# A change to a kernel

A Trainium2 kernel in raw Bass for eight cores. Each change is traced through the code before it is run; then its result is given, and at the end why.

## The inputs

From the reference program:

~~~python
kernel_name = 'mk_seq_preln_d1_jaxref_4096_1f4364'
def setup_inputs(seed: int = 0):
    np.random.seed(seed)
    _w = jnp.asarray
    def _L0_attn_setup():
        import jax, jax.numpy as jnp
        import numpy as np
        BLOCK_H = 32
        BLOCK_W = 32
        N_FEAT = 4096
        K_FEAT = 4096
        key = jax.random.key(seed)
        k1, k2, k3 = jax.random.split(key, 3)
        data = jax.random.normal(k1, (4, 1024, K_FEAT), dtype=jnp.float32)
        weight = jax.random.normal(k2, (N_FEAT, K_FEAT), dtype=jnp.float32) * 0.02
        nb, kb = (N_FEAT // BLOCK_H, K_FEAT // BLOCK_W)
        block_pattern = jax.random.randint(k3, (nb, kb), 0, 2, dtype=jnp.int32)
        mask = jnp.repeat(jnp.repeat(block_pattern, BLOCK_H, axis=0), BLOCK_W, axis=1)
        return {'data': data, 'weight': weight, 'mask': mask}
    _L0_attn_in = _L0_attn_setup()
    def _L0_ffn_setup():
        import jax, jax.numpy as jnp
        import numpy as np
        R = 16
        NUM_EXPERTS = 8
        TOP_K = 2
        LORA_ALPHA = 32
        SCALING = LORA_ALPHA / R
        key = jax.random.key(seed)
        ks = jax.random.split(key, 6)
        d_in, d_out = (4096, 4096)
        x = jax.random.normal(ks[0], (4, 2048, d_in), dtype=jnp.float32)
        W_base = jax.random.normal(ks[1], (d_out, d_in), dtype=jnp.float32) * 0.02
        b_base = jax.random.normal(ks[2], (d_out,), dtype=jnp.float32) * 0.02
        W_router = jax.random.normal(ks[3], (NUM_EXPERTS, d_in), dtype=jnp.float32) * 0.01
        A = jax.random.normal(ks[4], (NUM_EXPERTS, R, d_in), dtype=jnp.float32) * 0.02
        B = jax.random.normal(ks[5], (NUM_EXPERTS, d_out, R), dtype=jnp.float32) * 0.02
        return {'x': x, 'W_base': W_base, 'b_base': b_base, 'W_router': W_router, 'A': A, 'B': B}
    _L0_ffn_in = _L0_ffn_setup()
    _d = {
        "L0_attn_data": _L0_attn_in["data"],
        "L0_attn_weight": _L0_attn_in["weight"],
        "L0_attn_mask": _L0_attn_in["mask"],
        "L0_ffn_W_base": _L0_ffn_in["W_base"],
        "L0_ffn_b_base": _L0_ffn_in["b_base"],
        "L0_ffn_W_router": _L0_ffn_in["W_router"],
        "L0_ffn_A": _L0_ffn_in["A"],
        "L0_ffn_B": _L0_ffn_in["B"],
    }
    _x0 = _d["L0_attn_data"]
    _d["L0_attn_data"] = jax.random.normal(jax.random.fold_in(jax.random.key(seed), 1), (2, 4096, 4096), dtype=_x0.dtype)
    del _x0
    return _d
~~~

## The kernel

This version passes the check below.

~~~python
import numpy as np
import ml_dtypes
import concourse.bass as bass
import concourse.mybir as mybir
from concourse.bass_utils import run_bass_kernel_spmd
F32 = mybir.dt.float32
BF16 = mybir.dt.bfloat16
I32 = mybir.dt.int32
AF = mybir.ActivationFunctionType
ALU = mybir.AluOpType
AX = mybir.AxisListType
D = 4096
NT = 32
T = 1024
TC = T + 2
PC = 342
N_CORES = 8
NWB = 4
NXC = 16
NST = 4
def build_core_program():
    nc = bass.Bass("TRN2", target_bir_lowering=False, dynamic_dma_scratch_size=16384)
    xt_in = nc.dram_tensor("xt_in", [NT, 128, T], F32, kind="ExternalInput").ap()
    w1_in = nc.dram_tensor("w1_in", [NT, 128, D], F32, kind="ExternalInput").ap()
    mk_in = nc.dram_tensor("mk_in", [NT, 128, D], I32, kind="ExternalInput").ap()
    w2_in = nc.dram_tensor("w2_in", [NT, 128, D], F32, kind="ExternalInput").ap()
    a_in = nc.dram_tensor("a_in", [128, D], F32, kind="ExternalInput").ap()
    b_in = nc.dram_tensor("b_in", [128, D], F32, kind="ExternalInput").ap()
    cst_in = nc.dram_tensor("cst_in", [128, 580], F32, kind="ExternalInput").ap()
    yt_out = nc.dram_tensor("yt_out", [NT, 128, T], F32, kind="ExternalOutput").ap()
    from contextlib import ExitStack
    with ExitStack() as ctx:
        e = ctx.enter_context
        X = e(nc.sbuf_tensor([128, NT, TC], BF16))
        X1 = e(nc.sbuf_tensor([128, NT, TC], BF16))
        W = e(nc.sbuf_tensor([128, NWB, D], BF16))
        MK = e(nc.sbuf_tensor([128, 2, D], BF16))
        ms = e(nc.sbuf_tensor([128, 2, 128], BF16))
        mb = e(nc.sbuf_tensor([128, 2, 128], BF16))
        rbc = e(nc.sbuf_tensor([128, TC], F32))
        nbc = e(nc.sbuf_tensor([128, TC], F32))
        tt_ = e(nc.sbuf_tensor([128, TC], F32))
        uu_ = e(nc.sbuf_tensor([128, TC], F32))
        sq = e(nc.sbuf_tensor([128, 2, T], BF16))
        cst = e(nc.sbuf_tensor([128, 580], F32))
        wrs = e(nc.sbuf_tensor([128, NT, 32], BF16))
        onesb = e(nc.sbuf_tensor([128, 128], BF16))
        onesf = e(nc.sbuf_tensor([128, 128], F32))
        idb = e(nc.sbuf_tensor([128, 128], BF16))
        bdb = e(nc.sbuf_tensor([128, 128], BF16))
        pickb = e(nc.sbuf_tensor([128, 16], BF16))
        q32 = e(nc.sbuf_tensor([128, 16], F32))
        qr = e(nc.sbuf_tensor([128, 16], F32))
        q3 = e(nc.sbuf_tensor([128, 48], BF16))
        r3b = e(nc.sbuf_tensor([128, 128], BF16))
        eps = e(nc.sbuf_tensor([128, 1], F32))
        wsum = e(nc.sbuf_tensor([128, 8], F32))
        crb = e(nc.sbuf_tensor([128, 8], F32))
        ltok = e(nc.sbuf_tensor([128, 80], F32))
        tok = e(nc.sbuf_tensor([128, 64], F32))
        rt = e(nc.sbuf_tensor([128, 10, 64], F32))
        psl = [e(nc.psum_tensor(f"pslot{i}", [128, 1536], F32)) for i in range(2)]
        pS = e(nc.psum_tensor("pstat", [128, 512], F32))
        pM = e(nc.psum_tensor("pmisc", [128, 512], F32))
        x1flat = X1[:].rearrange("p a c -> p (a c)")
        xflat = X[:].rearrange("p a c -> p (a c)")
        ln2f = xflat[:, 0:8192].bitcast(F32)
        ln1f = x1flat[:, 16 * TC:16 * TC + 1024].bitcast(F32)
        ssb = [ln1f[:, 0:512], ln2f[:, 0:512]]
        bdf, idf = cst[:, 0:128], cst[:, 128:256]
        sel, pick = cst[:, 256:276], cst[:, 276:292]
        bias, wr32 = cst[:, 292:324], cst[:, 324:580]
        bp = xflat[:, 8192:8192 + D]
        hw = xflat[:, 12288:12288 + TC]
        cexp = xflat[:, 13824:13824 + T]
        yst = [xflat[:, 16384 + 2048 * i:16384 + 2048 * (i + 1)].bitcast(F32) for i in range(NST)]
        mean_t = tok[:, 0:8]
        rstd_t = q32[:, 0:8]
        nmr_t = q32[:, 8:16]
        var_t = tok[:, 24:32]
        sd_t = tok[:, 32:40]
        m2_t = tok[:, 40:48]
        mx_t = tok[:, 48:56]
        sc_t = tok[:, 56:64]
        sCst = e(nc.semaphore("consts_landed"))
        sX = [e(nc.semaphore(f"x_chunk{c}_landed")) for c in range(NXC)]
        sM = [e(nc.semaphore(f"mask_slot{i}_landed")) for i in range(2)]
        sW = [e(nc.semaphore(f"weight_slot{i}_landed")) for i in range(NWB)]
        sMh = [e(nc.semaphore(f"mask_tile1_half{h}_landed")) for h in range(2)]
        sWq = [[e(nc.semaphore(f"weight_tile{n}_quarter{q}_landed")) for q in range(4)] for n in (1, 2)]
        sBp = e(nc.semaphore("lora_b_landed"))
        sIni = e(nc.semaphore("vector_constants_ready"))
        sDv = e(nc.semaphore("vector_own_chain"))
        sRed = e(nc.semaphore("mask_tile_summed"))
        sBd = e(nc.semaphore("mask_blocks_summed"))
        sMk = e(nc.semaphore("weight_tile_masked"))
        sMq = e(nc.semaphore("weight_quarter_masked"))
        sSq = e(nc.semaphore("x_squares_ready"))
        sS1 = e(nc.semaphore("x_stats_matmuls_done"))
        sSc = e(nc.semaphore("stats_copied"))
        sLt = e(nc.semaphore("stats_turned"))
        sVr = e(nc.semaphore("variance_ready"))
        sSd = e(nc.semaphore("deviation_ready"))
        sSp = e(nc.semaphore("factors_split"))
        sFl = e(nc.semaphore("factors_flipped"))
        sRt = e(nc.semaphore("factor_rows_ready"))
        sBc = e(nc.semaphore("broadcast_matmuls_done"))
        sCa = e(nc.semaphore("broadcast_copied"))
        sP = e(nc.semaphore("first_product_tile_done"))
        sEv = e(nc.semaphore("first_product_psum_free"))
        sX1 = e(nc.semaphore("x1_tile_ready"))
        sQ1 = e(nc.semaphore("x1_squares_ready"))
        sS2 = e(nc.semaphore("x1_stats_matmuls_done"))
        sA = e(nc.semaphore("lora_a_done"))
        sAe = e(nc.semaphore("lora_a_psum_free"))
        sDf = e(nc.semaphore("router_difference_ready"))
        sEx = e(nc.semaphore("router_exp_ready"))
        sCx = e(nc.semaphore("combine_spread"))
        sCm = e(nc.semaphore("combine_turned"))
        sHw = e(nc.semaphore("lora_hw_ready"))
        sF = e(nc.semaphore("second_product_tile_done"))
        sFe = e(nc.semaphore("second_product_psum_free"))
        sY = e(nc.semaphore("out_tile_ready"))
        sSt = [e(nc.semaphore(f"out_slot{i}_stored")) for i in range(NST)]
        def piece(slot, c):
            return psl[slot][:, 512 * c:512 * c + PC]
        def pieces3(slot):
            return psl[slot][:].rearrange("p (b c) -> p b c", c=512)[:, :, 0:PC]
        def as3(ap):
            return ap.rearrange("p (b c) -> p b c", c=PC)
        def colsum(slot):
            return psl[slot][:, 1024 + 340:1024 + 341]
        def w_landed(i):
            return 16 * (i // NWB + (0 if i % NWB in (1, 2) else 1))
        def mask_landed(n):
            return 16 * (n // 2 + (0 if n % 2 == 1 else 1))
        def prog_sync(y):
            y.dma_start(cst[:], cst_in).then_inc(sCst, 16)
            for n in range(NT - 1):
                y.wait_ge(sY, n + 1)
                y.dma_start(yt_out[n], yst[n % NST][:, 0:T]).then_inc(sSt[n % NST], 16)
            last = NT - 1
            for i, (lo, hi) in enumerate(((684, 1024), (0, 342), (342, 684))):
                y.wait_ge(sY, last + 1 + i)
                y.dma_start(yt_out[last][:, lo:hi], yst[last % NST][:, lo:hi]).then_inc(sSt[last % NST], 16)
            for i in range(NST):
                y.wait_ge(sSt[i], 16 * (NT // NST + (2 if i == last % NST else 0)))
        def prog_pool(g):
            def load_mask(n):
                if n >= 2:
                    g.wait_ge(sRed, n - 1)
                g.dma_start(MK[:, n % 2, :], mk_in[n], max_dma_last_dim=8192).then_inc(sM[n % 2], 16)
            def load_w1(n):
                if n >= NWB:
                    g.wait_ge(sP, n - NWB + 1)
                g.dma_start(W[:, n % NWB, :], w1_in[n], max_dma_last_dim=8192).then_inc(sW[n % NWB], 16)
            def load_x(c):
                g.dma_start(X[:, 2 * c:2 * c + 2, 0:T], xt_in[2 * c:2 * c + 2].rearrange("a p t -> p a t"),
                            max_dma_last_dim=8192).then_inc(sX[c], 16)
            load_mask(0)
            load_w1(0)
            for c in range(NXC):
                load_x(c)
            for n in (1, 2):
                if n == 1:
                    for h in range(2):
                        half = slice(2048 * h, 2048 * (h + 1))
                        g.dma_start(MK[:, 1, half], mk_in[1, :, half], max_dma_last_dim=8192).then_inc(sMh[h], 16)
                else:
                    load_mask(n)
                for q in range(4):
                    g.dma_start(W[:, n, 1024 * q:1024 * (q + 1)], w1_in[n, :, 1024 * q:1024 * (q + 1)],
                                max_dma_last_dim=8192).then_inc(sWq[n - 1][q], 16)
            for n in range(3, NT):
                load_mask(n)
                load_w1(n)
            g.wait_ge(sP, NT - NWB + 1)
            g.dma_start(W[:, NT % NWB, :], a_in, max_dma_last_dim=8192).then_inc(sW[NT % NWB], 16)
            for n in range(NT):
                i = NT + 1 + n
                if i - NWB < NT:
                    g.wait_ge(sP, i - NWB + 1)
                elif i - NWB == NT:
                    g.wait_ge(sA, 1)
                else:
                    g.wait_ge(sF, i - NWB - NT)
                g.dma_start(W[:, i % NWB, :], w2_in[n], max_dma_last_dim=8192).then_inc(sW[i % NWB], 16)
                if n == 2:
                    g.wait_ge(sP, NT)
                    g.dma_start(bp, b_in, max_dma_last_dim=8192).then_inc(sBp, 16)
        def prog_scalar(a):
            for kt in range(NT):
                a.wait_ge(sX[kt // 2], 16)
                if kt >= 2:
                    a.wait_ge(sS1, kt - 1)
                a.activation(sq[:, kt % 2, :], X[:, kt, 0:T], AF.Square).then_inc(sSq, 1)
            def sums_out(r):
                a.activation(ssb[r], pS[:], AF.Copy).then_inc(sSc, 1)
            def deviation(r):
                a.wait_ge(sVr, r + 1)
                a.activation(sd_t, var_t, AF.Sqrt, bias=eps[:]).then_inc(sSd, 1)
            def copy_factors(r):
                for i, (bc, bank) in enumerate(((rbc, pS), (rbc, pM), (nbc, pS), (nbc, pM))):
                    a.wait_ge(sBc, 4 * r + i + 1)
                    a.activation(bc[:, 512 * (i % 2):512 * (i % 2 + 1)], bank[:], AF.Copy).then_inc(sCa, 1)
            a.wait_ge(sS1, NT)
            sums_out(0)
            deviation(0)
            copy_factors(0)
            for n in range(NT):
                a.wait_ge(sX1, n + 1)
                if n < 2:
                    a.wait_ge(sS1, NT)
                else:
                    a.wait_ge(sS2, 2 * (n // 2))
                a.activation(sq[:, n % 2, :], X1[:, n, 0:T], AF.Square).then_inc(sQ1, 1)
            a.wait_ge(sS2, NT)
            sums_out(1)
            deviation(1)
            a.wait_ge(sDf, 1)
            a.activation(rt[:, 5, :], rt[:, 4, :], AF.Exp).then_inc(sEx, 1)
            copy_factors(1)
        def prog_vector(v):
            dv = 0
            def own(ins):
                nonlocal dv
                ins.then_inc(sDv, 1)
                dv += 1
                v.wait_ge(sDv, dv)
            def reduce_mask(n):
                m = MK[:, n % 2, :]
                v.wait_ge(sM[n % 2], mask_landed(n))
                own(v.tensor_tensor(m[:, 0:2048], m[:, 0:2048], m[:, 2048:4096], op=ALU.add))
                own(v.tensor_tensor(m[:, 0:1024], m[:, 0:1024], m[:, 1024:2048], op=ALU.add))
                own(v.tensor_tensor(m[:, 0:512], m[:, 0:512], m[:, 512:1024], op=ALU.add))
                own(v.tensor_tensor(m[:, 0:256], m[:, 0:256], m[:, 256:512], op=ALU.add))
                if n >= 2:
                    v.wait_ge(sBd, n - 1)
                v.tensor_tensor(ms[:, n % 2, :], m[:, 0:128], m[:, 128:256], op=ALU.add).then_inc(sRed, 1)
            def reduce_half(h):
                m = MK[:, 1, 2048 * h:2048 * (h + 1)]
                v.wait_ge(sMh[h], 16)
                own(v.tensor_tensor(m[:, 0:1024], m[:, 0:1024], m[:, 1024:2048], op=ALU.add))
                own(v.tensor_tensor(m[:, 0:512], m[:, 0:512], m[:, 512:1024], op=ALU.add))
                own(v.tensor_tensor(m[:, 0:256], m[:, 0:256], m[:, 256:512], op=ALU.add))
                own(v.tensor_tensor(m[:, 0:128], m[:, 0:128], m[:, 128:256], op=ALU.add))
            def compare_quarters(n):
                v.wait_ge(sBd, n + 1)
                if n == 2:
                    v.wait_ge(sMk, 1)
                own(v.tensor_single_scalar(mb[:, n % 2, :], (psl[1][:, 1024:1152] if n == 1 else pM[:, 0:128]),
                                           0.0, op=ALU.is_gt))
            def mask_quarters(n, quarters):
                mbn = mb[:, n % 2, :].rearrange("p (k j) -> p k j", j=4)
                for q in quarters:
                    v.wait_ge(sWq[n - 1][q], 16)
                    w4 = W[:, n, 1024 * q:1024 * (q + 1)].rearrange("p (k r j) -> p k r j", k=8, j=4)
                    v.tensor_tensor(w4, w4, mbn[:, 8 * q:8 * (q + 1)].unsqueeze(2).broadcast_to([128, 8, 32, 4]),
                                    op=ALU.mult).then_inc(sMq, 1)
            def mask_weights(n):
                v.wait_ge(sBd, n + 1)
                if n in (3, 4):
                    v.wait_ge(sMq, 4 * (n - 2))
                elif n >= 5:
                    v.wait_ge(sMk, n - 3)
                own(v.tensor_single_scalar(mb[:, n % 2, :], pM[:, 0:128], 0.0, op=ALU.is_gt))
                v.wait_ge(sW[n % NWB], w_landed(n))
                w4 = W[:, n % NWB, :].rearrange("p (k r j) -> p k r j", k=NT, j=4)
                v.tensor_tensor(w4, w4,
                                mb[:, n % 2, :].rearrange("p (k j) -> p k j", j=4).unsqueeze(2)
                                .broadcast_to([128, NT, 32, 4]),
                                op=ALU.mult).then_inc(sMk, 1)
            def variance(r):
                v.wait_ge(sLt, r + 1)
                if r == 1:
                    own(v.tensor_copy(crb[:], pM[:, 128:136]))
                own(v.tensor_copy(ltok[:], pM[:, 0:80]))
                lt3 = ltok[:].rearrange("p (t c) -> p t c", c=10)
                own(v.tensor_copy(mean_t, lt3[:, :, 8]))
                own(v.tensor_tensor(m2_t, mean_t, mean_t, op=ALU.mult))
                v.tensor_tensor(var_t, lt3[:, :, 9], m2_t, op=ALU.subtract).then_inc(sVr, 1)
            def factors(r):
                v.wait_ge(sSd, r + 1)
                own(v.reciprocal(rstd_t, sd_t))
                own(v.scalar_tensor_tensor(nmr_t, mean_t, -1.0, rstd_t, op0=ALU.mult, op1=ALU.mult))
                own(v.tensor_copy(q3[:, 0:16], q32[:]))
                own(v.tensor_tensor(qr[:], q32[:], q3[:, 0:16], op=ALU.subtract))
                own(v.tensor_copy(q3[:, 16:32], qr[:]))
                own(v.tensor_tensor(qr[:], qr[:], q3[:, 16:32], op=ALU.subtract))
                v.tensor_copy(q3[:, 32:48], qr[:]).then_inc(sSp, 1)
            def factor_rows(r):
                v.wait_ge(sFl, r + 1)
                v.tensor_copy(r3b[0:48, :], pM[0:48, 256:384]).then_inc(sRt, 1)
            def evict1_psum(n):
                slot = n % 2
                v.wait_ge(sP, n + 1)
                if n >= 1:
                    v.wait_ge(sX1, n)
                own(v.scalar_tensor_tensor(uu_[:, 0:T], nbc[:, 0:T], colsum(slot), X[:, n, 0:T],
                                           op0=ALU.mult, op1=ALU.add))
                v.tensor_tensor(as3(tt_[:]), pieces3(slot), as3(rbc[:]), op=ALU.mult).then_inc(sEv, 1)
            def evict1_sum(n):
                v.wait_ge(sEv, n + 1)
                v.tensor_tensor(X1[:, n, 0:T], tt_[:, 0:T], uu_[:, 0:T], op=ALU.add).then_inc(sX1, 1)
            v.memset(onesf[:], 1.0)
            v.memset(onesb[:], 1.0)
            v.memset(wrs[:], 1.0)
            v.memset(eps[:], 1e-5)
            v.memset(rbc[:], 0.0)
            v.memset(X[:, :, T:TC], 1.0)
            own(v.memset(X1[:, :, T:TC], 1.0))
            v.wait_ge(sCst, 16)
            v.tensor_copy(bdb[:], bdf).then_inc(sIni, 1)
            v.tensor_copy(idb[:], idf)
            v.tensor_copy(pickb[:], pick)
            own(v.tensor_copy(wrs[:, :, 0:8], wr32.rearrange("p (k c) -> p k c", c=8)))
            v.tensor_reduce(wsum[:], wrs[:, :, 0:8].rearrange("p k c -> p c k"), axis=AX.X,
                            op=ALU.add).then_inc(sIni, 1)
            reduce_mask(0)
            mask_weights(0)
            reduce_half(0)
            variance(0)
            reduce_half(1)
            v.tensor_tensor(ms[:, 1, :], MK[:, 1, 0:128], MK[:, 1, 2048:2176], op=ALU.add).then_inc(sRed, 1)
            compare_quarters(1)
            mask_quarters(1, (0,))
            factors(0)
            mask_quarters(1, (1, 2, 3))
            factor_rows(0)
            v.wait_ge(sCa, 4)
            evict1_psum(0)
            reduce_mask(2)
            compare_quarters(2)
            mask_quarters(2, (0, 1, 2, 3))
            evict1_sum(0)
            evict1_psum(1)
            evict1_sum(1)
            reduce_mask(3)
            for n in range(2, NT + 1):
                if n >= 3:
                    evict1_psum(n - 1)
                    evict1_sum(n - 1)
                if n + 1 < NT:
                    mask_weights(n + 1)
                if n + 2 < NT:
                    reduce_mask(n + 2)
            variance(1)
            factors(1)
            lt3 = ltok[:].rearrange("p (t c) -> p t c", c=10)
            def r3(i):
                return rt[:, i, :].rearrange("p (t c) -> p t c", c=8)
            def over_e(ap):
                return ap.unsqueeze(2).broadcast_to([128, 8, 8])
            own(v.tensor_tensor(r3(0), crb[:].unsqueeze(1).broadcast_to([128, 8, 8]), over_e(mean_t), op=ALU.mult))
            own(v.tensor_tensor(r3(1), lt3[:, :, 0:8], r3(0), op=ALU.subtract))
            own(v.tensor_tensor(r3(2), r3(1), over_e(rstd_t), op=ALU.mult))
            own(v.tensor_reduce(mx_t, r3(2), axis=AX.X, op=ALU.max))
            v.tensor_tensor(r3(4), r3(2), over_e(mx_t), op=ALU.subtract).then_inc(sDf, 1)
            own(v.tensor_tensor(r3(3), r3(2), over_e(mx_t), op=ALU.is_equal))
            own(v.scalar_tensor_tensor(rt[:, 6, :], rt[:, 3, :], -1e30, rt[:, 2, :], op0=ALU.mult, op1=ALU.add))
            own(v.tensor_reduce(m2_t, r3(6), axis=AX.X, op=ALU.max))
            own(v.tensor_tensor(r3(7), r3(6), over_e(m2_t), op=ALU.is_equal))
            own(v.tensor_tensor(r3(8), r3(3), r3(7), op=ALU.add))
            factor_rows(1)
            v.wait_ge(sEx, 1)
            own(v.tensor_tensor(r3(9), r3(5), r3(8), op=ALU.mult))
            own(v.tensor_reduce(sc_t, r3(9), axis=AX.X, op=ALU.add))
            own(v.reciprocal(var_t, sc_t))
            own(v.scalar_tensor_tensor(sc_t, var_t, 2.0, sd_t, op0=ALU.mult, op1=ALU.mult))
            own(v.tensor_tensor(r3(0), r3(9), over_e(sc_t), op=ALU.mult))
            v.tensor_copy(cexp.rearrange("p (t c r) -> p t c r", c=8, r=16),
                          r3(0).unsqueeze(3).broadcast_to([128, 8, 8, 16])).then_inc(sCx, 1)
            v.wait_ge(sA, 1)
            v.wait_ge(sCa, 8)
            own(v.tensor_tensor(as3(tt_[:]), pieces3(0), as3(rbc[:]), op=ALU.mult))
            v.scalar_tensor_tensor(uu_[:, 0:T], nbc[:, 0:T], colsum(0), tt_[:, 0:T],
                                   op0=ALU.mult, op1=ALU.add).then_inc(sAe, 1)
            v.wait_ge(sAe, 1)
            v.memset(hw[:, T:TC], 0.0)
            v.wait_ge(sCm, 1)
            v.tensor_tensor(hw[:, 0:512], uu_[:, 0:512], pS[:], op=ALU.mult)
            v.tensor_tensor(hw[:, 512:T], uu_[:, 512:T], pM[:], op=ALU.mult).then_inc(sHw, 1)
            for n in range(NT - 1):
                slot = (n + 1) % 2
                v.wait_ge(sF, n + 1)
                if n >= 1:
                    v.wait_ge(sY, n)
                else:
                    v.wait_ge(sHw, 1)
                own(v.scalar_tensor_tensor(uu_[:, 0:T], nbc[:, 0:T], colsum(slot), X1[:, n, 0:T],
                                           op0=ALU.mult, op1=ALU.add))
                v.tensor_tensor(as3(tt_[:]), pieces3(slot), as3(rbc[:]), op=ALU.mult).then_inc(sFe, 1)
                v.wait_ge(sFe, n + 1)
                if n >= NST:
                    v.wait_ge(sSt[n % NST], 16 * (n // NST))
                v.scalar_tensor_tensor(yst[n % NST][:, 0:T], tt_[:, 0:T], bias[:, n:n + 1], uu_[:, 0:T],
                                       op0=ALU.add, op1=ALU.add).then_inc(sY, 1)
            n = NT - 1
            slot = (n + 1) % 2
            v.wait_ge(sSt[n % NST], 16 * (n // NST))
            v.wait_ge(sF, NT)
            v.wait_ge(sY, n)
            own(v.scalar_tensor_tensor(uu_[:, 0:T], nbc[:, 0:T], colsum(slot), X1[:, n, 0:T],
                                       op0=ALU.mult, op1=ALU.add))
            for i, (c, lo, hi) in enumerate(((2, 684, 1024), (0, 0, 342), (1, 342, 684))):
                v.wait_ge(sF, NT + i)
                own(v.tensor_tensor(tt_[:, lo:hi], piece(slot, c)[:, 0:hi - lo], rbc[:, lo:hi], op=ALU.mult))
                v.scalar_tensor_tensor(yst[n % NST][:, lo:hi], tt_[:, lo:hi], bias[:, n:n + 1], uu_[:, lo:hi],
                                       op0=ALU.add, op1=ALU.add).then_inc(sY, 1)
        def prog_tensor(t):
            def lhs(i, kt):
                return W[:, i % NWB, 128 * kt:128 * (kt + 1)]
            def mm3(slot, i, kt, src, start, stop):
                for c in range(3):
                    ins = t.matmul(piece(slot, c), lhs(i, kt), src[:, kt, PC * c:PC * (c + 1)],
                                   start=start, stop=stop, skip_group_check=True)
                return ins
            def block_sums(n):
                t.wait_ge(sRed, n + 1)
                if n == 1:
                    t.wait_ge(sMk, 1)
                elif n in (2, 3):
                    t.wait_ge(sMq, 4 * (n - 1))
                elif n >= 4:
                    t.wait_ge(sMk, n - 2)
                t.matmul(psl[1][:, 1024:1152] if n == 1 else pM[:, 0:128], bdb[:], ms[:, n % 2, :],
                         start=True, stop=True, skip_group_check=True).then_inc(sBd, 1)
            def stat4(lw, src, b, kt, first, last):
                for q in range(4):
                    mov = src[:, kt, 512 * q:512 * (q + 1)] if q < 2 else sq[:, b, 512 * (q - 2):512 * (q - 1)]
                    ins = t.matmul(pS[32 * q:32 * (q + 1), :], lw if q < 2 else onesb[:, 0:32], mov,
                                   start=first, stop=last, skip_group_check=True)
                return ins
            def turn_stats(r):
                t.wait_ge(sSc, r + 1)
                lt = pM[:, 0:80].rearrange("p (h b c) -> p h b c", h=2, c=10)
                for b in range(4):
                    ins = t.matmul(lt[:, :, b, :], ssb[r][:, 128 * b:128 * (b + 1)],
                                   sel.rearrange("p (h c) -> p h c", c=10),
                                   start=(b == 0), stop=(b == 3), skip_group_check=True)
                ins.then_inc(sLt, 1)
            def flip(r):
                t.wait_ge(sSp, r + 1)
                t.matmul(pM[0:48, 256:384], q3[:, 0:48], idb[:], start=True, stop=True,
                         skip_group_check=True).then_inc(sFl, 1)
            def broadcast(r, s):
                if s == 0:
                    t.wait_ge(sRt, r + 1)
                for h, bank in ((0, pS), (1, pM)):
                    if s == 1:
                        t.wait_ge(sCa, 4 * r + h + 1)
                    for b in range(4):
                        i = 8 * s + 4 * h + b
                        ins = t.matmul(bank[:, 128 * b:128 * (b + 1)], pickb[0:48, i:i + 1].broadcast_to([48, 128]),
                                       r3b[0:48, :], start=(b == 0), stop=(b == 3), skip_group_check=True)
                    ins.then_inc(sBc, 1)
            t.wait_ge(sIni, 1)
            block_sums(0)
            t.wait_ge(sMk, 1)
            for c in range(NXC):
                t.wait_ge(sX[c], 16)
                for kt in (2 * c, 2 * c + 1):
                    ins = mm3(0, 0, kt, X, kt == 0, kt == NT - 1)
                if c == NXC - 1:
                    ins.then_inc(sP, 1)
                for kt in (2 * c, 2 * c + 1):
                    t.wait_ge(sSq, kt + 1)
                    stat4(onesb[:, 0:32], X, kt % 2, kt, kt == 0, kt == NT - 1).then_inc(sS1, 1)
            turn_stats(0)
            block_sums(1)
            for n in range(1, NT):
                slot = n % 2
                if n >= 3:
                    t.wait_ge(sMk, n - 1)
                if n >= 2:
                    t.wait_ge(sEv, n - 1)
                for kt in range(NT):
                    if n < 3 and kt % 8 == 0:
                        t.wait_ge(sMq, 4 * (n - 1) + kt // 8 + 1)
                    ins = mm3(slot, n, kt, X, kt == 0, kt == NT - 1)
                    if n == 1 and kt == 6:
                        flip(0)
                    if n == 1 and kt == 10:
                        broadcast(0, 0)
                    if n == 1 and kt == 14:
                        broadcast(0, 1)
                    if n == 1 and kt == 29:
                        t.wait_ge(sCa, 4)
                        block_sums(2)
                    if n >= 2 and n + 1 < NT and kt == (22 if n < 7 else 8):
                        block_sums(n + 1)
                    if n >= 2 and n % 2 == 0 and kt == 20:
                        for m in (n - 2, n - 1):
                            t.wait_ge(sQ1, m + 1)
                            stat4(wrs[:, m, :], X1, m % 2, m, m == 0, False).then_inc(sS2, 1)
                ins.then_inc(sP, 1)
            t.wait_ge(sW[NT % NWB], w_landed(NT))
            t.wait_ge(sEv, NT - 1)
            for kt in range(NT):
                if kt == NT - 1:
                    t.wait_ge(sX1, NT)
                ins = mm3(0, NT, kt, X1, kt == 0, kt == NT - 1)
                if kt == 1:
                    t.wait_ge(sIni, 2)
                    t.matmul(pM[:, 128:136], onesf[:], wsum[:], start=True, stop=True, skip_group_check=True)
                if kt == 14:
                    for m in (NT - 2, NT - 1):
                        t.wait_ge(sQ1, m + 1)
                        stat4(wrs[:, m, :], X1, m % 2, m, False, m == NT - 1).then_inc(sS2, 1)
                if kt == 19:
                    turn_stats(1)
            ins.then_inc(sA, 1)
            for n in range(NT):
                i = NT + 1 + n
                slot = (n + 1) % 2
                t.wait_ge(sW[i % NWB], w_landed(i))
                if n == 0:
                    t.wait_ge(sEv, NT)
                elif n == 1:
                    t.wait_ge(sAe, 1)
                    t.wait_ge(sCx, 1)
                    t.wait_ge(sCa, 8)
                    for tt in range(8):
                        bank = pS if tt < 4 else pM
                        ins = t.matmul(bank[:, 128 * (tt % 4):128 * (tt % 4 + 1)], cexp[:, 128 * tt:128 * (tt + 1)],
                                       idb[:], start=(tt % 4 == 0), stop=(tt % 4 == 3), skip_group_check=True)
                    ins.then_inc(sCm, 1)
                else:
                    t.wait_ge(sFe, n - 1)
                def lora_b(m, c):
                    return t.matmul(piece((m + 1) % 2, c), bp[:, 128 * m:128 * (m + 1)],
                                    hw[:, PC * c:PC * (c + 1)], start=False, stop=True, skip_group_check=True)
                if n < NT - 1:
                    for kt in range(NT):
                        mm3(slot, i, kt, X1, kt == 0, False)
                        if n == 0 and kt == 3:
                            flip(1)
                        if n == 0 and kt == 8:
                            broadcast(1, 0)
                        if n == 0 and kt == 13:
                            broadcast(1, 1)
                        if n == 1 and kt == 20:
                            t.wait_ge(sBp, 16)
                            t.wait_ge(sHw, 1)
                            for c in range(3):
                                ins = lora_b(0, c)
                            ins.then_inc(sF, 1)
                    if n >= 1:
                        for c in range(3):
                            ins = lora_b(n, c)
                        ins.then_inc(sF, 1)
                else:
                    for c in (2, 0, 1):
                        for kt in range(NT):
                            t.matmul(piece(slot, c), lhs(i, kt), X1[:, kt, PC * c:PC * (c + 1)],
                                     start=(kt == 0), stop=False, skip_group_check=True)
                        lora_b(n, c).then_inc(sF, 1)
        with nc.Block() as blk:
            @blk.gpsimd
            def _(g):
                prog_pool(g)
            @blk.sync
            def _(s):
                prog_sync(s)
            @blk.vector
            def _(v):
                prog_vector(v)
            @blk.scalar
            def _(a):
                prog_scalar(a)
            @blk.tensor
            def _(t):
                prog_tensor(t)
    return nc
def _turn_features(m):
    return m.reshape(NT, 4, 32, -1).transpose(0, 2, 1, 3).reshape(D, -1)
def _lay_square(w):
    wt = _turn_features(_turn_features(w).T)
    return np.ascontiguousarray(
        wt.reshape(NT, 128, NT, 128).transpose(2, 1, 0, 3)).reshape(NT, 128, D)
def _lay_mask(m):
    mt = _turn_features(m.T)
    return np.ascontiguousarray(
        mt.reshape(NT, 128, NT, 4, 32).transpose(2, 1, 4, 0, 3)).reshape(NT, 128, D)
def _consts():
    p = np.arange(128)
    idf = np.eye(128, dtype=np.float32)
    bd = (p[:, None] % 4 == p[None, :] % 4).astype(np.float32)
    sel = np.zeros((128, 2, 10), dtype=np.float32)
    for h in range(2):
        for c in range(8):
            sel[32 * h + c, h, c] = 1.0
        sel[32 * h + 8, h, 8] = 1.0 / D
        sel[64 + 32 * h + 8, h, 9] = 1.0 / D
    pick = np.zeros((128, 16), dtype=np.float32)
    for k in range(48):
        pick[k, k % 16] = 1.0
    return bd, idf, sel.reshape(128, 20), pick
def kernel(L0_attn_data, L0_attn_weight, L0_attn_mask, L0_ffn_W_base,
           L0_ffn_b_base, L0_ffn_W_router, L0_ffn_A, L0_ffn_B):
    x2d = np.asarray(L0_attn_data, dtype=np.float32).reshape(8192, D)
    consts = _consts()
    a_t = _turn_features(np.asarray(L0_ffn_A, dtype=np.float32).reshape(128, D).T)
    b_t = _turn_features(np.asarray(L0_ffn_B, dtype=np.float32).transpose(1, 0, 2).reshape(D, 128))
    r_t = _turn_features(np.asarray(L0_ffn_W_router, dtype=np.float32).T)
    bias = _turn_features(np.asarray(L0_ffn_b_base, dtype=np.float32).reshape(D, 1))
    shared = dict(
        w1_in=_lay_square(np.asarray(L0_attn_weight, dtype=np.float32)),
        mk_in=_lay_mask(np.asarray(L0_attn_mask, dtype=np.int32)),
        w2_in=_lay_square(np.asarray(L0_ffn_W_base, dtype=np.float32)),
        a_in=np.ascontiguousarray(a_t.reshape(NT, 128, 128).transpose(1, 0, 2)).reshape(128, D),
        b_in=np.ascontiguousarray(b_t.T),
        cst_in=np.concatenate(consts + (bias.reshape(NT, 128).T,
                                        r_t.reshape(NT, 128, 8).transpose(1, 0, 2).reshape(128, NT * 8)), axis=1))
    nc = build_core_program()
    in_maps = []
    for c in range(N_CORES):
        m = dict(shared)
        m["xt_in"] = np.ascontiguousarray(_turn_features(x2d[T * c:T * (c + 1), :].T)).reshape(NT, 128, T)
        in_maps.append(m)
    res = run_bass_kernel_spmd(nc, in_maps, core_ids=list(range(N_CORES)))
    out = np.empty((N_CORES * T, D), dtype=np.float32)
    for c, r in enumerate(res.results):
        yt = np.asarray(r["yt_out"]).reshape(NT, 32, 4, T).transpose(0, 2, 1, 3).reshape(D, T)
        out[T * c:T * (c + 1)] = yt.T
    return out.reshape(2, 4096, 4096)
~~~

## The check

Each version is built for the chip and then run in the instruction-level simulator with its race detector on. The run must end, and the outputs must be finite and agree with the reference within bounds. A version can fail by a data race, a semaphore race, a deadlock, NaN or inf, wrong values, a read of memory that it has not written, or a refusal by the build. The simulator fills memory that was never written with NaN and refuses most reads of bytes that still belong to an earlier tile.

## Change 1, to the kernel above

~~~diff
--- before.py
+++ after.py
@@ -17,7 +17,9 @@
 N_CORES = 8
 NWB = 4
 NXC = 16
-NST = 4
+NST = 2
+NR = 3
+NV = 18
 def build_core_program():
     nc = bass.Bass("TRN2", target_bir_lowering=False, dynamic_dma_scratch_size=16384)
     xt_in = nc.dram_tensor("xt_in", [NT, 128, T], F32, kind="ExternalInput").ap()
@@ -63,20 +65,20 @@
         pS = e(nc.psum_tensor("pstat", [128, 512], F32))
         pM = e(nc.psum_tensor("pmisc", [128, 512], F32))
         x1flat = X1[:].rearrange("p a c -> p (a c)")
-        xflat = X[:].rearrange("p a c -> p (a c)")
-        ln2f = xflat[:, 0:8192].bitcast(F32)
+        mkflat = MK[:].rearrange("p a c -> p (a c)")
+        sqflat = sq[:].rearrange("p a c -> p (a c)")
         ln1f = x1flat[:, 16 * TC:16 * TC + 1024].bitcast(F32)
-        ssb = [ln1f[:, 0:512], ln2f[:, 0:512]]
+        ssb = [ln1f[:, 0:512], mkflat[:, 0:1024].bitcast(F32)]
         bdf, idf = cst[:, 0:128], cst[:, 128:256]
         sel, pick = cst[:, 256:276], cst[:, 276:292]
         bias, wr32 = cst[:, 292:324], cst[:, 324:580]
-        bp = xflat[:, 8192:8192 + D]
-        hw = xflat[:, 12288:12288 + TC]
-        cexp = xflat[:, 13824:13824 + T]
-        yst = [xflat[:, 16384 + 2048 * i:16384 + 2048 * (i + 1)].bitcast(F32) for i in range(NST)]
+        bp = mkflat[:, D:2 * D]
+        yst = [mkflat[:, 2048 * i:2048 * (i + 1)].bitcast(F32) for i in range(NST)]
+        cexp = sqflat[:, 0:T]
+        hw = sqflat[:, 2 * T - TC:2 * T]
         mean_t = tok[:, 0:8]
         rstd_t = q32[:, 0:8]
-        nmr_t = q32[:, 8:16]
+        nmean_t = q32[:, 8:16]
         var_t = tok[:, 24:32]
         sd_t = tok[:, 32:40]
         m2_t = tok[:, 40:48]
@@ -118,6 +120,8 @@
         sCx = e(nc.semaphore("combine_spread"))
         sCm = e(nc.semaphore("combine_turned"))
         sHw = e(nc.semaphore("lora_hw_ready"))
+        sXv = e(nc.semaphore("x1_tile_centred_by_vector"))
+        sXg = e(nc.semaphore("x1_tile_centred_by_gpsimd"))
         sF = e(nc.semaphore("second_product_tile_done"))
         sFe = e(nc.semaphore("second_product_psum_free"))
         sY = e(nc.semaphore("out_tile_ready"))
@@ -128,19 +132,22 @@
             return psl[slot][:].rearrange("p (b c) -> p b c", c=512)[:, :, 0:PC]
         def as3(ap):
             return ap.rearrange("p (b c) -> p b c", c=PC)
+        def halves2(slot):
+            return psl[slot][:, 0:T]
         def colsum(slot):
             return psl[slot][:, 1024 + 340:1024 + 341]
         def w_landed(i):
             return 16 * (i // NWB + (0 if i % NWB in (1, 2) else 1))
         def mask_landed(n):
             return 16 * (n // 2 + (0 if n % 2 == 1 else 1))
+        LAST = ((0, 512), (512, 768), (768, 1024))
         def prog_sync(y):
             y.dma_start(cst[:], cst_in).then_inc(sCst, 16)
             for n in range(NT - 1):
                 y.wait_ge(sY, n + 1)
                 y.dma_start(yt_out[n], yst[n % NST][:, 0:T]).then_inc(sSt[n % NST], 16)
             last = NT - 1
-            for i, (lo, hi) in enumerate(((684, 1024), (0, 342), (342, 684))):
+            for i, (lo, hi) in enumerate(LAST):
                 y.wait_ge(sY, last + 1 + i)
                 y.dma_start(yt_out[last][:, lo:hi], yst[last % NST][:, lo:hi]).then_inc(sSt[last % NST], 16)
             for i in range(NST):
@@ -188,6 +195,10 @@
                 if n == 2:
                     g.wait_ge(sP, NT)
                     g.dma_start(bp, b_in, max_dma_last_dim=8192).then_inc(sBp, 16)
+                if n in (3, 4, 5):
+                    g.wait_ge(sCa, 8)
+                    for kt in range(NV + 5 * (n - 3), min(NV + 5 * (n - 2), NT)):
+                        g.tensor_tensor(X[:, kt, 0:T], X1[:, kt, 0:T], nbc[:, 0:T], op=ALU.add).then_inc(sXg, 1)
         def prog_scalar(a):
             for kt in range(NT):
                 a.wait_ge(sX[kt // 2], 16)
@@ -282,7 +293,7 @@
             def factors(r):
                 v.wait_ge(sSd, r + 1)
                 own(v.reciprocal(rstd_t, sd_t))
-                own(v.scalar_tensor_tensor(nmr_t, mean_t, -1.0, rstd_t, op0=ALU.mult, op1=ALU.mult))
+                own(v.tensor_single_scalar(nmean_t, mean_t, -1.0, op=ALU.mult))
                 own(v.tensor_copy(q3[:, 0:16], q32[:]))
                 own(v.tensor_tensor(qr[:], q32[:], q3[:, 0:16], op=ALU.subtract))
                 own(v.tensor_copy(q3[:, 16:32], qr[:]))
@@ -296,17 +307,18 @@
                 v.wait_ge(sP, n + 1)
                 if n >= 1:
                     v.wait_ge(sX1, n)
-                own(v.scalar_tensor_tensor(uu_[:, 0:T], nbc[:, 0:T], colsum(slot), X[:, n, 0:T],
-                                           op0=ALU.mult, op1=ALU.add))
-                v.tensor_tensor(as3(tt_[:]), pieces3(slot), as3(rbc[:]), op=ALU.mult).then_inc(sEv, 1)
+                v.scalar_tensor_tensor(as3(tt_[:]), as3(nbc[:]), colsum(slot), pieces3(slot),
+                                       op0=ALU.mult, op1=ALU.add).then_inc(sEv, 1)
+                v.wait_ge(sEv, n + 1)
+                own(v.tensor_tensor(uu_[:, 0:T], tt_[:, 0:T], rbc[:, 0:T], op=ALU.mult))
             def evict1_sum(n):
-                v.wait_ge(sEv, n + 1)
-                v.tensor_tensor(X1[:, n, 0:T], tt_[:, 0:T], uu_[:, 0:T], op=ALU.add).then_inc(sX1, 1)
+                v.tensor_tensor(X1[:, n, 0:T], uu_[:, 0:T], X[:, n, 0:T], op=ALU.add).then_inc(sX1, 1)
             v.memset(onesf[:], 1.0)
             v.memset(onesb[:], 1.0)
             v.memset(wrs[:], 1.0)
             v.memset(eps[:], 1e-5)
             v.memset(rbc[:], 0.0)
+            v.memset(nbc[:], 0.0)
             v.memset(X[:, :, T:TC], 1.0)
             own(v.memset(X1[:, :, T:TC], 1.0))
             v.wait_ge(sCst, 16)
@@ -344,6 +356,9 @@
                     mask_weights(n + 1)
                 if n + 2 < NT:
                     reduce_mask(n + 2)
+            def centre(lo, hi):
+                for kt in range(lo, hi):
+                    v.tensor_tensor(X[:, kt, 0:T], X1[:, kt, 0:T], nbc[:, 0:T], op=ALU.add).then_inc(sXv, 1)
             variance(1)
             factors(1)
             lt3 = ltok[:].rearrange("p (t c) -> p t c", c=10)
@@ -372,14 +387,16 @@
                           r3(0).unsqueeze(3).broadcast_to([128, 8, 8, 16])).then_inc(sCx, 1)
             v.wait_ge(sA, 1)
             v.wait_ge(sCa, 8)
-            own(v.tensor_tensor(as3(tt_[:]), pieces3(0), as3(rbc[:]), op=ALU.mult))
-            v.scalar_tensor_tensor(uu_[:, 0:T], nbc[:, 0:T], colsum(0), tt_[:, 0:T],
+            v.scalar_tensor_tensor(as3(tt_[:]), as3(nbc[:]), colsum(0), pieces3(0),
                                    op0=ALU.mult, op1=ALU.add).then_inc(sAe, 1)
             v.wait_ge(sAe, 1)
+            own(v.tensor_tensor(uu_[:, 0:T], tt_[:, 0:T], rbc[:, 0:T], op=ALU.mult))
+            centre(0, 3)
+            v.wait_ge(sCm, 1)
             v.memset(hw[:, T:TC], 0.0)
-            v.wait_ge(sCm, 1)
             v.tensor_tensor(hw[:, 0:512], uu_[:, 0:512], pS[:], op=ALU.mult)
             v.tensor_tensor(hw[:, 512:T], uu_[:, 512:T], pM[:], op=ALU.mult).then_inc(sHw, 1)
+            centre(3, 8)
             for n in range(NT - 1):
                 slot = (n + 1) % 2
                 v.wait_ge(sF, n + 1)
@@ -387,25 +404,30 @@
                     v.wait_ge(sY, n)
                 else:
                     v.wait_ge(sHw, 1)
-                own(v.scalar_tensor_tensor(uu_[:, 0:T], nbc[:, 0:T], colsum(slot), X1[:, n, 0:T],
-                                           op0=ALU.mult, op1=ALU.add))
-                v.tensor_tensor(as3(tt_[:]), pieces3(slot), as3(rbc[:]), op=ALU.mult).then_inc(sFe, 1)
-                v.wait_ge(sFe, n + 1)
+                if n < NR:
+                    v.scalar_tensor_tensor(as3(tt_[:]), as3(nbc[:]), colsum(slot), pieces3(slot),
+                                           op0=ALU.mult, op1=ALU.add).then_inc(sFe, 1)
+                    v.wait_ge(sFe, n + 1)
+                    own(v.tensor_tensor(uu_[:, 0:T], tt_[:, 0:T], rbc[:, 0:T], op=ALU.mult))
+                else:
+                    v.tensor_tensor(uu_[:, 0:T], halves2(slot), rbc[:, 0:T], op=ALU.mult).then_inc(sFe, 1)
+                    v.wait_ge(sFe, n + 1)
                 if n >= NST:
                     v.wait_ge(sSt[n % NST], 16 * (n // NST))
-                v.scalar_tensor_tensor(yst[n % NST][:, 0:T], tt_[:, 0:T], bias[:, n:n + 1], uu_[:, 0:T],
+                v.scalar_tensor_tensor(yst[n % NST][:, 0:T], uu_[:, 0:T], bias[:, n:n + 1], X1[:, n, 0:T],
                                        op0=ALU.add, op1=ALU.add).then_inc(sY, 1)
+                if n == 0:
+                    centre(8, 13)
+                elif n == 1:
+                    centre(13, NV)
             n = NT - 1
             slot = (n + 1) % 2
             v.wait_ge(sSt[n % NST], 16 * (n // NST))
-            v.wait_ge(sF, NT)
             v.wait_ge(sY, n)
-            own(v.scalar_tensor_tensor(uu_[:, 0:T], nbc[:, 0:T], colsum(slot), X1[:, n, 0:T],
-                                       op0=ALU.mult, op1=ALU.add))
-            for i, (c, lo, hi) in enumerate(((2, 684, 1024), (0, 0, 342), (1, 342, 684))):
+            for i, (lo, hi) in enumerate(LAST):
                 v.wait_ge(sF, NT + i)
-                own(v.tensor_tensor(tt_[:, lo:hi], piece(slot, c)[:, 0:hi - lo], rbc[:, lo:hi], op=ALU.mult))
-                v.scalar_tensor_tensor(yst[n % NST][:, lo:hi], tt_[:, lo:hi], bias[:, n:n + 1], uu_[:, lo:hi],
+                own(v.tensor_tensor(uu_[:, lo:hi], psl[slot][:, 512 * i:512 * i + hi - lo], rbc[:, lo:hi], op=ALU.mult))
+                v.scalar_tensor_tensor(yst[n % NST][:, lo:hi], uu_[:, lo:hi], bias[:, n:n + 1], X1[:, n, lo:hi],
                                        op0=ALU.add, op1=ALU.add).then_inc(sY, 1)
         def prog_tensor(t):
             def lhs(i, kt):
@@ -415,6 +437,10 @@
                     ins = t.matmul(piece(slot, c), lhs(i, kt), src[:, kt, PC * c:PC * (c + 1)],
                                    start=start, stop=stop, skip_group_check=True)
                 return ins
+            def mm2(slot, i, kt, start):
+                for h in range(2):
+                    t.matmul(halves2(slot)[:, 512 * h:512 * (h + 1)], lhs(i, kt), X[:, kt, 512 * h:512 * (h + 1)],
+                             start=start, stop=False, skip_group_check=True)
             def block_sums(n):
                 t.wait_ge(sRed, n + 1)
                 if n == 1:
@@ -530,9 +556,19 @@
                 def lora_b(m, c):
                     return t.matmul(piece((m + 1) % 2, c), bp[:, 128 * m:128 * (m + 1)],
                                     hw[:, PC * c:PC * (c + 1)], start=False, stop=True, skip_group_check=True)
+                def lora_b_at(m, at, lo, hi):
+                    return t.matmul(psl[(m + 1) % 2][:, at:at + hi - lo], bp[:, 128 * m:128 * (m + 1)], hw[:, lo:hi],
+                                    start=False, stop=True, skip_group_check=True)
                 if n < NT - 1:
                     for kt in range(NT):
-                        mm3(slot, i, kt, X1, kt == 0, False)
+                        if n < NR:
+                            mm3(slot, i, kt, X1, kt == 0, False)
+                        else:
+                            if n == NR and kt < NV:
+                                t.wait_ge(sXv, kt + 1)
+                            elif n == NR:
+                                t.wait_ge(sXg, kt + 1 - NV)
+                            mm2(slot, i, kt, kt == 0)
                         if n == 0 and kt == 3:
                             flip(1)
                         if n == 0 and kt == 8:
@@ -545,16 +581,20 @@
                             for c in range(3):
                                 ins = lora_b(0, c)
                             ins.then_inc(sF, 1)
-                    if n >= 1:
+                    if 1 <= n < NR:
                         for c in range(3):
                             ins = lora_b(n, c)
                         ins.then_inc(sF, 1)
+                    elif n >= NR:
+                        for h in range(2):
+                            ins = lora_b_at(n, 512 * h, 512 * h, 512 * (h + 1))
+                        ins.then_inc(sF, 1)
                 else:
-                    for c in (2, 0, 1):
+                    for p, (lo, hi) in enumerate(LAST):
                         for kt in range(NT):
-                            t.matmul(piece(slot, c), lhs(i, kt), X1[:, kt, PC * c:PC * (c + 1)],
+                            t.matmul(psl[slot][:, 512 * p:512 * p + hi - lo], lhs(i, kt), X[:, kt, lo:hi],
                                      start=(kt == 0), stop=False, skip_group_check=True)
-                        lora_b(n, c).then_inc(sF, 1)
+                        lora_b_at(n, 512 * p, lo, hi).then_inc(sF, 1)
         with nc.Block() as blk:
             @blk.gpsimd
             def _(g):
~~~

### Trace

1. The diff, in order.
 - `NST = 2`, `NR = 3`, `NV = 18`: two output slots, three raw tiles, and a split of the centring work.
 - `ssb[1]`, `bp` and `yst` move from X to MK; `cexp` and `hw` move to `sq`. `nmr_t` becomes `nmean_t`.
 - New semaphores `sXv` and `sXg`; new view `halves2`; new ranges `LAST`, used by the sync queue.
 - Pool adds X1 + nbc into X for kt 18..31, at n = 3, 4, 5.
 - `factors` now writes -mean. `evict1_psum` and `evict1_sum` are reordered, and `nbc` gets a memset.
 - Vector gets `centre`, a new LoRA-A eviction, the memset of `hw` behind `sCm`, and new second-product evictions.
 - Tensor gets `mm2`, `lora_b_at`, the waits on `sXv`/`sXg` at n == 3, and the last tile in three ranges.

2. MK layout, in bf16 elements: slot 0 is 0:4096 and slot 1 is 4096:8192. `ssb[1]` is 0:1024, `yst[0]` is 0:2048, `yst[1]` is 2048:4096 and `bp` is 4096:8192. Only `ssb[1]` and `yst[0]` share bytes. The reader of `ssb[1]` is `turn_stats(1)`, which raises sLt to 2. Vector takes `sLt >= 2` in `variance(1)`, far ahead of its first `yst` write, so that overlap is ordered.

3. Can `ssb[1]` land on mask data still in use? Scalar writes it after `a.wait_ge(sS2, NT)`. The 32nd sS2 follows sQ1 = 32, which follows sX1 = 32. Vector raises that after `reduce_mask(30)` and `reduce_mask(31)`, whose last adds also feed `block_sums` through sRed. The mask loads were awaited there as well. Closed by the sX1 chain.

4. Can the `bp` load overwrite mask tile 31? Pool issues it after `g.wait_ge(sP, NT)`. Product tile 31 runs behind the masked weights of tile 31, behind sBd = 32, behind sRed = 32. sRed sits on the add that last reads slot 1.

5. `sq` holds 2048 elements per partition. `cexp` is 0:1024. `hw` starts at 2048 - 1026 = 1022 and ends at 2048, so it overlaps `cexp` by two elements. Is `hw` written while Tensor still reads `cexp`? `v.wait_ge(sCm, 1)` now stands before the memset and both multiplies; sCm is on the last of the eight `cexp` matmuls, and matmuls complete in program order, as the Trainium skill's TensorE page states. The older readers of `sq`, the stats matmuls of tiles 30 and 31, precede sLt = 2, which Vector holds before it writes `cexp`. Ordered on both sides.

6. New first-product eviction: `(nbc * colsum) + pieces3`, then times rbc, then plus X. With nbc = -mean this is rstd·(Wx - mean·W1) + x, the same quantity as before. Operands: nbc in SBUF, one PSUM tensor and a PSUM pointer scalar. The Trainium skill's PSUM page allows one PSUM tensor input and does not count pointer scalars, so it is legal. The three-piece view reads nbc columns 1024:1026; `v.memset(nbc[:], 0.0)` writes them and Scalar fills only 0:1024. No NaN source there.

7. Dependencies there: sEv sits on the only PSUM reader, and Vector waits for it before reading tt_. The multiply is `own`, so `evict1_sum` sees a finished uu_, even where tile 2's mask work stands between. The next tile waits `sX1 >= n` before uu_ is replaced, and tt_ was already consumed by an `own` instruction.

8. Who else uses X when centring begins? Vector holds sP = 32, sA = 1 and sCa = 8 by then. The first-product matmuls are done; the last residual read, in `evict1_sum(31)`, raised sX1 = 32, which Tensor took before sA. Second-product tiles 0..2 read X1. `centre` therefore overwrites dead data. Pool holds sP = 32 and sCa = 8; the latter follows sRt = 2 from Vector, after all the X1 writes and X reads. Vector covers kt 0..17 and Pool 18..31: disjoint. nbc round 1 is complete at sCa = 8 and never rewritten. GpSimd touches SBUF only.

9. Counts. Vector increments sXv by 3 + 5 + 5 + 5 = 18. Pool's ranges are 18..22, 23..27, 28..31: 14. Tensor at n == 3 waits up to sXv 18 and sXg 14. Both match, each from one engine.

10. Deadlock by hand. Pool n = 3 loads i = 36 (slot 0) after sA, then waits sCa 8; weights 33..35 are already queued, so Tensor's n = 0 reaches flip and both broadcasts without Pool. Pool n = 4 waits sF 1, raised at Tensor n = 1, kt 20, after sHw and `bp`. sHw needs sCm, issued at the start of Tensor n = 1 once sAe, sCx and sCa hold; Vector raises sAe before `centre(0, 3)`. Pool n = 5 waits sF 2, at the end of Tensor n = 1. Tensor n = 3 waits sFe 2, raised before `centre(13, NV)`. No increment needed by n = 3 lies behind n = 3 itself, so there is no cycle.

11. LoRA A: sAe frees slot 0 after the single PSUM read; uu_ is `own`, so the `hw` multiplies find it finished. Loop n = 0 waits sHw before reusing uu_. The factor sd in `cexp` still cancels the later rbc, and `hw[:, T:TC]` is zero, leaving colsum untouched.

12. Second product. n = 0, 1, 2 use pieces; n = 3 uses slot 0, banks 0 and 1, after sFe 2 released tile 1. Tile 16 waits sFe 15, which freed tile 14's slot. In `mm2`, start at kt 0 covers each full bank separately, and `lora_b_at(n, 512h, 512h, 512(h+1))` adds to the same columns. Result: rstd·(W(x1-mean)+LoRA) + bias + x1, with no colsum needed. The extra bf16 rounding of the centred X resembles the rounding X1 already carries.

13. Last tile: slot 0, ranges 0:512, 512:768, 768:1024 in banks 0, 1, 2 at 0, 512, 1024. Tensor waits sFe 30 (tile 29). Vector reads `512 * i` with the same width after sF 32, 33, 34, so a read and the next range's matmuls use different banks. The uu_ overwrite is covered by `v.wait_ge(sY, n)` at 31.

14. Store slots: tile 2 waits sSt[0] ≥ 16; tile 31 waits sSt[1] ≥ 240, from 15 odd stores. At the end sSt[0] reaches 256 and sSt[1] 15·16 + 48 = 288, equal to 16·(16+2). Slot reuse keeps one store in flight per semaphore until the three disjoint pieces at the end.

15. Weighing: no fault was found. The riskiest new access is `hw` over the tail of `cexp`, closed by `v.wait_ge(sCm, 1)` ahead of the memset; next is Pool's writing of X, closed by `g.wait_ge(sCa, 8)`. The remaining doubt is tolerance of the extra rounding. The forecast is a pass.

Verdict before the run: it passes the check (chance of passing: 88 in 100).

### Result

The version passed the check. It also gave the right result on a Trainium2 chip.

## Why change 1 passed

A near version failed with a data race:

~~~text
PsumBankConflict: PSUM bank conflict (core 0): DVE READ(pslot0) and the earlier PE WRITE(pslot0) both use PSUM bank 1, partitions 0-31, and nothing orders them: the earlier instruction is PE instruction #5739 and engine DVE is only synchronized with PE instructions through #5718.
Prior Instruction I-7778 :  PE Matmult out=[dt.float32@pslot0_set+768:[[1536, 128], [1, 256]]] in=[dt.bfloat16@X_43_set+21288:[[32832, 128], [1, 256]], dt.bfloat16@W_45_set+2560:[[16384, 128], [1, 128]]] start_tensor_calc=False stop_tensor_calc=False tile_size=(128, 128) tile_position=(0, 0) 
[cut]
~~~

From that version to this one:

~~~diff
--- before.py
+++ after.py
@@ -427,5 +427,5 @@
             for i, (lo, hi) in enumerate(LAST):
                 v.wait_ge(sF, NT + i)
-                own(v.tensor_tensor(uu_[:, lo:hi], halves2(slot)[:, lo:hi], rbc[:, lo:hi], op=ALU.mult))
+                own(v.tensor_tensor(uu_[:, lo:hi], psl[slot][:, 512 * i:512 * i + hi - lo], rbc[:, lo:hi], op=ALU.mult))
                 v.scalar_tensor_tensor(yst[n % NST][:, lo:hi], uu_[:, lo:hi], bias[:, n:n + 1], X1[:, n, lo:hi],
                                        op0=ALU.add, op1=ALU.add).then_inc(sY, 1)
@@ -557,6 +557,6 @@
                     return t.matmul(piece((m + 1) % 2, c), bp[:, 128 * m:128 * (m + 1)],
                                     hw[:, PC * c:PC * (c + 1)], start=False, stop=True, skip_group_check=True)
-                def lora_b_at(m, lo, hi):
-                    return t.matmul(halves2((m + 1) % 2)[:, lo:hi], bp[:, 128 * m:128 * (m + 1)], hw[:, lo:hi],
+                def lora_b_at(m, at, lo, hi):
+                    return t.matmul(psl[(m + 1) % 2][:, at:at + hi - lo], bp[:, 128 * m:128 * (m + 1)], hw[:, lo:hi],
                                     start=False, stop=True, skip_group_check=True)
                 if n < NT - 1:
@@ -588,12 +588,12 @@
                     elif n >= NR:
                         for h in range(2):
-                            ins = lora_b_at(n, 512 * h, 512 * (h + 1))
+                            ins = lora_b_at(n, 512 * h, 512 * h, 512 * (h + 1))
                         ins.then_inc(sF, 1)
                 else:
-                    for lo, hi in LAST:
+                    for p, (lo, hi) in enumerate(LAST):
                         for kt in range(NT):
-                            t.matmul(halves2(slot)[:, lo:hi], lhs(i, kt), X[:, kt, lo:hi],
+                            t.matmul(psl[slot][:, 512 * p:512 * p + hi - lo], lhs(i, kt), X[:, kt, lo:hi],
                                      start=(kt == 0), stop=False, skip_group_check=True)
-                        lora_b_at(n, lo, hi).then_inc(sF, 1)
+                        lora_b_at(n, 512 * p, lo, hi).then_inc(sF, 1)
         with nc.Block() as blk:
             @blk.gpsimd
~~~

The place most easily broken is the last tile, where Vector drains one column range while Tensor still accumulates the next. `LAST` splits 1024 columns as 0:512, 512:768, 768:1024. Here each range has its own bank: `psl[slot][:, 512 * p:512 * p + hi - lo]` puts them at 0, 512 and 1024 of slot 0, banks 0, 1 and 2, and Vector reads `psl[slot][:, 512 * i:512 * i + hi - lo]` after `v.wait_ge(sF, NT + i)`.

The near version used `halves2(slot)[:, lo:hi]`, so ranges 1 and 2 sat at 512 and 768, both in bank 1. Its message names a matmul writing `pslot0_set+768` with 256 columns from X, which is the third range, against a Vector read of pslot0 in bank 1. The read is that of range 512:768, released by sF = 33: the X offset 21288 is 20·1026 + 768, so #5739 is kt 20 of the third range, the 21st matmul after #5718, and #5718 is the LoRA matmul that raises sF to 33. The third range raises only 34, so nothing orders the two. Disjoint columns do not help: the rule, in the message and in the Trainium skill's PSUM page, goes by bank and 32-partition quadrant. The same page gives a start matmul's clearing as one whole bank, so separate banks also keep the groups apart.

The move also needs `lora_b_at` to take `at`, so the LoRA term lands at the same place while reading `hw[:, lo:hi]`.

The trace in hindsight. The forecast was right. Step 13 decided it: offsets 0, 512, 1024 in banks 0, 1, 2, with each read in a different bank from the next range's matmuls. Step 15 ranked the `hw` tail over `cexp` as riskiest, whereas the near run failed in the last tile's banks. Its open doubt, the tolerance of the extra bf16 rounding, is settled by the pass and the chip result.

To carry over. When a last output tile is split so that Vector drains one column range while Tensor writes the next, compute the PSUM bank of every range from its offset; disjoint columns in one 2 KiB bank still conflict.
